# A change to a kernel

A Trainium2 kernel in raw Bass. Each change is traced through the code before it is run; then its result is given, and at the end why.

## The inputs

The reference program's inputs, by name, type and shape:

~~~text
L0_attn_hidden_states: float32 [8, 1024, 256]
L0_attn_norm_w: float32 [256]
L0_attn_norm_b: float32 [256]
L0_attn_in_proj_w: float32 [256, 1024]
L0_attn_conv_w: float32 [512, 4]
L0_attn_conv_b: float32 [512]
L0_attn_x_proj_w: float32 [512, 96]
L0_attn_dt_proj_w: float32 [64, 512]
L0_attn_dt_proj_b: float32 [512]
L0_attn_A_log: float32 [512, 16]
L0_attn_D_param: float32 [512]
L0_attn_out_proj_w: float32 [512, 256]
L0_ffn_w_gate: float32 [704, 256]
L0_ffn_w_up: float32 [704, 256]
L0_ffn_w_down: float32 [256, 704]
~~~

## The kernel

This version passes the check below. Parts that the changes do not touch are left out, as marked.

~~~python
from contextlib import ExitStack
import concourse.bass as bass
from concourse import mybir
ALU = mybir.AluOpType
ACT = mybir.ActivationFunctionType
AX_X = mybir.AxisListType.X
F32 = mybir.dt.float32
BF16 = mybir.dt.bfloat16
I32 = mybir.dt.int32
P = 128
EPS = 1e-5
QBLOCK = 16
MAGIC = 1.5 * 2.0**22
EXPONENT = 0x7F800000
BELOW_ONE = 1.0 - 2.0**-23
KNEE = 2.0**22 * 77.0 / 64.0
ROOT = (0.17 * 2.0**22) ** 0.5
def span(eng, step, first, last, body, base):
    lo = body
    rounds = (last - body - lo) // body
    for i in range(first, lo):
        step(i, base + i)
    with eng.Fori(0, rounds) as it:
        for j in range(body):
            step(lo + j, it * body + (base + lo + j))
    for i in range(lo + rounds * body, last):
        step(i, base + i)
def blocks(ap):
    return ap.rearrange("p (n b) -> p n b", b=QBLOCK)
def spread(ap):
    return ap.unsqueeze(2).to_broadcast([ap.shape[0], ap.shape[1], QBLOCK])
class Alloc:
    def __init__(self, nc, ctx, prefix):
        self.nc, self.ctx, self.prefix = nc, ctx, prefix
    def sb(self, name, shape, dt=F32):
        return self.ctx.enter_context(self.nc.sbuf_tensor(self.prefix + name, shape, dt))
    def ps(self, name, shape, dt=F32):
        return self.ctx.enter_context(self.nc.psum_tensor(self.prefix + "ps_" + name, shape, dt))
    def sem(self, name):
        return self.nc.alloc_semaphore(name=self.prefix + name)
CHUNKS = 4
SLOTS = 16
NCH = 8
NST = 16
TAPS = 4
RANK = 64
QT = 256
RING = 8
class MixerConstants:
    def __init__(self, a, D, DI, XP):
        KD = D // P
# ... lines 52 to 61 left out
        self.aneg = a.sb("a_neg", [P, DI // NCH])
# ... lines 63 to 72 left out
def prepare(nc, ctx, block, pst, w_gate, w_up, w_down, ident, wgu, wd, wgu_out, wd_out, stored, const, norm_w,
            norm_b, in_proj_w, conv_w, conv_b, x_proj_w, dt_proj_w, dt_proj_b, A_log, D_param, out_proj_w):
    F, D = w_gate.shape
    RG = 88
    NG = F // RG
    ND = D // P
    KD = -(-F // P)
    LASTK = F - (KD - 1) * P
    DI = conv_w.shape[0]
# ... lines 82 to 85 left out
    amax, scale, recip = ([a.sb(f"{name}{w}", [r.shape[0], r.shape[1] // QBLOCK]) for w, r in enumerate(raw)]
                          for name in ("amax", "scale", "recip"))
# ... lines 88 to 118 left out
    def _(sp):
        sp.dma_start(raw[0][:, :].rearrange("p (s d) -> p s d", s=NG),
                     w_gate.rearrange("(s p) d -> p s d", p=RG)).then_inc(loaded[0], 16)
        sp.dma_start(raw[1][:, :].rearrange("p (s d) -> p s d", s=NG),
                     w_up.rearrange("(s p) d -> p s d", p=RG)).then_inc(loaded[1], 16)
        sp.dma_start(raw[2][:, :].rearrange("p (s f) -> p s f", s=ND),
                     w_down.rearrange("(s p) f -> p s f", p=P)).then_inc(loaded[2], 16)
        loads = [(const.w_in[:, :, :], in_proj_w.rearrange("(k p) n -> p k n", p=P)),
                 (const.w_x[:, :, :], x_proj_w.rearrange("(c p) n -> p c n", p=P)),
                 (const.w_dt[:, :], dt_proj_w),
                 (const.w_out[:, :, :], out_proj_w.rearrange("(c p) n -> p c n", p=P)),
                 (const.cw[:, :, :], conv_w.rearrange("(c p) j -> p c j", p=P)),
                 (alog[:, :], A_log.rearrange("(g d) n -> g (d n)", d=NCH))]
        vectors = [(const.cb, conv_b), (const.dtb, dt_proj_b), (const.dpar, D_param),
                   (const.nw, norm_w), (const.nb, norm_b)]
        for to, of in loads:
            sp.dma_start(to, of).then_inc(mixer_loaded, 16)
        for to, of in vectors:
            for k in range(to.shape[1]):
                sp.dma_start(to[:, k:k + 1], of[k * P:(k + 1) * P].rearrange("(p a) -> p a", a=1))\
                  .then_inc(mixer_loaded, 16)
    @block.gpsimd
    def _(pool):
        nc.gpsimd.memset(ident[:, :], 0.0).then_inc(ident_zero, 1)
        pool.wait_ge(ident_zero, 1)
        nc.gpsimd.affine_select(out=ident[:, :], in_=ident[:, :], compare_op=ALU.not_equal, fill=1.0,
                                base=0, pattern=[[-1, P]], channel_multiplier=1).then_inc(ident_done, 1)
        G = nc.gpsimd
        def divide(w):
            pool.wait_ge(scales_done, w + 1)
            G.tensor_tensor(blocks(xn[w][:, :]), blocks(raw[w][:, :]), spread(recip[w][:, :]), ALU.mult)\
             .then_inc(divided, 1)
        divide(0)
        divide(1)
        steps = [0]
        def then(ins):
            steps[0] += 1
            ins.then_inc(const_step, 1)
            pool.wait_ge(const_step, steps[0])
        G.memset(const.mhalf[:, :], -0.5)
        G.memset(const.one_eps[:, :], 1.0 + EPS)
        G.memset(const.eps_sq[:, :], EPS * EPS)
        G.memset(const.minus[:, :], -1.0)
        G.memset(const.zeros[:, :, :], 0.0)
        G.memset(const.sel_bc[:, :, :], 0.0)
        G.memset(const.red[:, :, :, :], 0.0)
        then(G.memset(const.sel[:, :, :], 0.0))
        for i in range(4):
            for s in range(3):
                then(G.affine_select(out=const.sel[:, i, :].rearrange("p (n d) -> p n d", d=NCH),
                                     in_=const.sel[:, i, :].rearrange("p (n d) -> p n d", d=NCH),
                                     compare_op=ALU.not_equal, fill=1.0, base=-(32 * s + 8 * i),
                                     pattern=[[0, NST], [-1, NCH]], channel_multiplier=1))
        for wh in range(2):
            v = const.sel_bc[:, wh, :].rearrange("p (n d) -> p n d", d=NCH)
            then(G.affine_select(out=v, in_=v, compare_op=ALU.not_equal, fill=1.0,
                                 base=-(RANK + NST * wh), pattern=[[-1, NST], [0, NCH]], channel_multiplier=1))
        pool.wait_ge(red8_done, 1)
        for i in range(4):
            G.tensor_copy(const.red[:, i, i, :], red8[:, :])
        divide(2)
    @block.vector
    def _(dve):
        steps = [0]
        def then(ins):
            steps[0] += 1
            ins.then_inc(dve_step, 1)
            dve.wait_ge(dve_step, steps[0])
        def block_scales(w):
            m, s, r = amax[w], scale[w], recip[w]
            dve.wait_ge(loaded[w], 16)
            then(nc.vector.tensor_reduce(m[:, :], blocks(raw[w][:, :]), AX_X, ALU.max,
                                         apply_absolute_value=True))
            then(nc.vector.tensor_scalar(s[:, :], m[:, :], 1.0 / 6.0, 1e-12, ALU.mult, ALU.max))
            then(nc.vector.reciprocal(r[:, :], s[:, :]))
            nc.vector.tensor_scalar(r[:, :], r[:, :], BELOW_ONE, None, ALU.mult).then_inc(scales_done, 1)
        def to_grid(w):
            xs, es = xn[w][:, :], e[w][:, :]
            dve.wait_ge(divided, w + 1)
            then(nc.vector.tensor_scalar(es.bitcast(I32), xs.bitcast(I32), EXPONENT, None, ALU.bitwise_and))
            then(nc.vector.tensor_scalar(es, es, 1.0, None, ALU.max))
            then(nc.vector.scalar_tensor_tensor(xs, es, MAGIC, xs, ALU.mult, ALU.add))
            then(nc.vector.scalar_tensor_tensor(xs, es, MAGIC, xs, ALU.mult, ALU.subtract, reverse1=True))
            nc.vector.tensor_tensor(blocks(raw[w][:, :]), blocks(xs), spread(scale[w][:, :]), ALU.mult)\
              .then_inc(quantised, 1)
        block_scales(0)
        block_scales(1)
        to_grid(0)
        block_scales(2)
        dve.wait_ge(ident_done, 1)
        nc.vector.tensor_reduce(red8[:, :], ident[:, :].rearrange("p (n d) -> p d n", d=NCH), AX_X, ALU.add)\
          .then_inc(red8_done, 1)
        to_grid(1)
        to_grid(2)
    @block.tensor
    def _(pe):
        pe.wait_ge(ident_done, 1)
        for n, (w, src, rows, cols, dst) in enumerate(turns):
            pe.wait_ge(quantised, w + 1)
            if n >= 2:
                pe.wait_ge(kept, n - 1)
            nc.tensor.transpose(pst[0:cols, n % 2, 0:rows], src, ident[0:rows, 0:rows]).then_inc(turned, 1)
        pe.wait_ge(alog_sorted, 1)
        pe.wait_ge(kept, len(turns) - 1)
        nc.tensor.transpose(pst[:, len(turns) % 2, 0:DI // NCH], alog_nd[:, :], ident[0:DI // NCH, 0:DI // NCH])\
          .then_inc(alog_turned, 1)
    @block.scalar
    def _(act):
        for n, (w, src, rows, cols, dst) in enumerate(turns):
            if w == 1 and turns[n - 1][0] == 0:
                act.wait_ge(ident_done, 1)
                act.wait_ge(mixer_loaded, mixer_loads)
                nc.scalar.activation(alog_nd[:, :].rearrange("g (n d) -> g n d", d=NCH),
                                     alog[:, :].rearrange("g (d n) -> g n d", d=NCH), ACT.Copy)\
                  .then_inc(alog_sorted, 1)
                for c in range(CHUNKS):
                    nc.scalar.activation(const.d_diag[:, c, :], ident[:, :], ACT.Copy, scale=const.dpar[:, c:c + 1])
                    for t in range(TAPS):
                        nc.scalar.activation(const.conv_diag[:, c, t, :], ident[:, :], ACT.Copy,
                                             scale=const.cw[:, c, t:t + 1])
            act.wait_ge(turned, n + 1)
            nc.scalar.activation(dst, pst[0:cols, n % 2, 0:rows], ACT.Copy).then_inc(kept, 1)
        act.wait_ge(alog_turned, 1)
        nc.scalar.activation(const.aneg[:, :], pst[:, len(turns) % 2, 0:DI // NCH], ACT.Exp).then_inc(alog_exp, 1)
        act.wait_ge(alog_exp, 1)
        nc.scalar.activation(const.aneg[:, :], const.aneg[:, :], ACT.Copy, scale=-1.0)
        act.wait_ge(kept, len(turns))
        act.dma_start(wgu_out, wgu[:, :, :]).then_inc(stored, 16)
        act.dma_start(wd_out[:, 0:KD - 1, :], wd[:, 0:KD - 1, :]).then_inc(stored, 16)
        act.dma_start(wd_out[0:LASTK, KD - 1, :], wd[0:LASTK, KD - 1, :]).then_inc(stored, 16)
# ... lines 249 to 298 left out
def ffn(nc, ctx, block, ps_turned, call, sig, src, dst, ident, wgu, wd,
        prepared=None, stored=None, wgu_in=None, wd_in=None, dst_normed=None, const=None):
    T, D = src.shape[0] // (2 * P), src.shape[1]
    F = wgu.shape[2] // 2
    NX, NH = D // QBLOCK, F // QBLOCK
    KX, KH = D // P, -(-F // P)
    LASTK = F - (KH - 1) * P
# ... lines 306 to 340 left out
    LATE = 0 if dst_normed is None else 2
# ... lines 342 to 346 left out
    V = nc.vector
    def on(j, i, off):
        return j + off >= 0 and (not isinstance(i, int) or j + off < T)
    def load_count(t, tj):
        return 16 * (t // 8 + 1) if isinstance(t, int) else (t - tj % 8) * 2 + 16
    def store_count(t, tj, ring):
        return 16 * (t // ring + 1) if isinstance(t, int) else (t - tj % ring) * (16 // ring) + 16
    @block.sync
    def _(sp):
        def pair(dram, t):
            return dram[bass.ds(t * (2 * P), 2 * P), :].rearrange("(t p) d -> p t d", p=P)
        def step(j, i):
            if on(j, i, -2):
                sp.wait_ge(sig.y_done, i * 2 - 2)
            if on(j, i, 6):
                sp.dma_start(x[:, (j + 6) % 8, :, :], pair(src, i + (6 - base))).then_inc(sig.x_loaded[(j + 6) % 8], 16)
            if on(j, i, -2):
                sp.dma_start(pair(dst, i - (base + 2)), y[:, (j - 2) % 4, :, :]).then_inc(sig.y_stored[(j - 2) % 4], 16)
            if dst_normed is not None and on(j, i, -5):
                sp.wait_ge(sig.yn_done, i - 4)
                sp.dma_start(pair(dst_normed, i - (base + 5)), yn[:, (j - 5) % 2, :, :])                  .then_inc(sig.yn_stored[(j - 5) % 2], 16)
        step(-6, base - 6)
        step(-5, base - 5)
        if wgu_in is not None:
            sp.dma_start(wgu[:, :, :], wgu_in).then_inc(sig.w_loaded, 16)
            sp.dma_start(wd[:, 0:KH - 1, :], wd_in[:, 0:KH - 1, :]).then_inc(sig.w_loaded, 16)
            sp.dma_start(wd[0:LASTK, KH - 1, :], wd_in[0:LASTK, KH - 1, :]).then_inc(sig.w_loaded, 16)
        span(sp, step, -4, T + 2 + LATE * 3 // 2, 8, base)
        for r in range(4):
            sp.wait_ge(sig.y_stored[r], 16 * (T // 4) * (call + 1))
        if dst_normed is not None:
            for r in range(2):
                sp.wait_ge(sig.yn_stored[r], 16 * (T // 2))
        if stored is not None:
            sp.wait_ge(stored, 48)
    @block.vector
    def _(dve):
# ... lines 384 to 386 left out
        def gated(t, j, i):
            dve.wait_ge(sig.silu_done, i * 2 + (t + 1))
            if t == 0 and on(j, i, -2):
                dve.wait_ge(sig.hn_done, i - 1)
            V.tensor_tensor(h[:, j % 2, t * F:(t + 1) * F], sg[:, t, :], psG[:, F:2 * F], ALU.mult)\
             .then_inc(sig.h_done, 1)
        def result(t, j, i):
            dve.wait_ge(sig.down_done, i * 2 + (t - 3))
            if t == 0 and on(j, i, -6):
                dve.wait_ge(sig.y_stored[(j - 2) % 4], store_count(i - 6, j - 6, 4))
                if dst_normed is not None:
                    dve.wait_ge(sig.yn_done, i - 5)
            V.scalar_tensor_tensor(y[:, (j - 2) % 4, t, :], psD, 0.5, x[:, (j - 2) % 8, t, :],
                                   ALU.mult, ALU.add).then_inc(sig.y_done, 1)
        def step(j, i):
# ... lines 402 to 465 left out
            A = dst_normed is not None and on(j, i, -3)
# ... lines 467 to 491 left out
    def _(pool):
        G = nc.gpsimd
        def step(j, i):
            if on(j, i, 4):
                m, r, f = mv[:, j % 2, :, :], rstd[:, j % 2, :], shift[:, j % 2, :]
                pool.wait_ge(sig.mv_done, i + 5)
                G.tensor_tensor(m[:, :, 1], m[:, :, 1], eps[:, :], ALU.add).then_inc(sig.var_eps, 1)
                pool.wait_ge(sig.var_eps, i + 5)
                if on(j, i, 2):
                    pool.wait_ge(sig.xn_done, i + 3)
                G.tensor_tensor(r, m[:, :, 1], mhalf[:, :], ALU.pow).then_inc(sig.rstd_done, 1)
                pool.wait_ge(sig.rstd_done, i + 5)
                G.tensor_tensor(f, m[:, :, 0], r, ALU.mult).then_inc(sig.mean_scaled, 1)
                pool.wait_ge(sig.mean_scaled, i + 5)
                G.tensor_tensor(f, f, minus[:, :], ALU.mult).then_inc(sig.shift_done, 1)
            if on(j, i, -1):
                l2 = (j - 1) % 2
                pool.wait_ge(sig.hround_done, i)
                if on(j, i, -3):
                    pool.wait_ge(sig.h_turned, i * 2 - 4)
                G.tensor_tensor(blocks(hq[:, l2, :]), blocks(hn[:, l2, :]), spread(hs[:, (j - 1) % 4, :]),
                                ALU.mult).then_inc(sig.hq_done, 1)
            if on(j, i, 0):
                pool.wait_ge(sig.hr_done, i + 1)
                if on(j, i, -2):
                    pool.wait_ge(sig.hq_done, i - 1)
                G.tensor_tensor(blocks(hn[:, j % 2, :]), blocks(h[:, j % 2, :]), spread(hr[:, :]),
                                ALU.mult).then_inc(sig.hn_done, 1)
            if dst_normed is not None and on(j, i, -3):
                pool.wait_ge(sig.y_mv_done, i - 2)
                if on(j, i, -4):
                    pool.wait_ge(sig.yn_done, i - 3)
                G.tensor_tensor(yvar[:, :], ymv[:, :, 1], const.one_eps[:, :], ALU.mult).then_inc(sig.y_var_scaled, 1)
                pool.wait_ge(sig.y_var_scaled, i - 2)
                G.tensor_tensor(yvar[:, :], yvar[:, :], const.eps_sq[:, :], ALU.add).then_inc(sig.y_var_done, 1)
                pool.wait_ge(sig.y_var_done, i - 2)
                G.tensor_tensor(yrstd[:, :], yvar[:, :], const.mhalf[:, :], ALU.pow).then_inc(sig.y_rstd_done, 1)
                pool.wait_ge(sig.y_rstd_done, i - 2)
                G.tensor_tensor(yshift[:, :], ymv[:, :, 0], yrstd[:, :], ALU.mult).then_inc(sig.y_mean_scaled, 1)
                pool.wait_ge(sig.y_mean_scaled, i - 2)
                G.tensor_tensor(yshift[:, :], yshift[:, :], const.minus[:, :], ALU.mult).then_inc(sig.y_shift_done, 1)
        pool.wait_ge(sig.const_set, call + 1)
        span(pool, step, -4, T + 1 + LATE, 8, base)
    @block.scalar
    def _(act):
        A = nc.scalar
        def keep_h(t, j, i):
            act.wait_ge(sig.h_turned, i * 2 + (t - 3))
            if on(j, i, -3):
                act.wait_ge(sig.down_done, i * 2 + (t - 5))
            A.activation(hT[:, t, 0:(KH - 1) * P], psH[:, 0:(KH - 1) * P], ACT.Copy)
            A.activation(hT[0:LASTK, t, (KH - 1) * P:KH * P],
                         psH[0:LASTK, (KH - 1) * P:KH * P], ACT.Copy).then_inc(sig.hT_kept, 1)
        def keep_x(t, j, i):
            act.wait_ge(sig.x_turned, i * 2 + (t + 3))
            if t == 0 and on(j, i, -1):
                act.wait_ge(sig.gate_up_done, i * 2)
            A.activation(xT[:, (j + 1) % 2, t * D:(t + 1) * D], psX[t], ACT.Copy).then_inc(sig.xT_kept, 1)
        def silu(t, j, i):
            act.wait_ge(sig.gate_up_done, i * 2 + (t + 1))
            A.activation(sg[:, t, :], psG[:, 0:F], ACT.Silu).then_inc(sig.silu_done, 1)
        def step(j, i):
            if on(j, i, 1):
                act.wait_ge(sig.xt_done, i + 2)
                if on(j, i, 0):
                    act.wait_ge(sig.xround_done, i + 1)
                A.activation(xk[:, :], xt[:, :], ACT.Square, scale=ROOT).then_inc(sig.xk_done, 1)
            if on(j, i, -2):
                keep_h(0, j, i)
            if on(j, i, 0):
                silu(0, j, i)
            if on(j, i, -1):
                act.wait_ge(sig.hn_done, i)
                if on(j, i, -2):
                    act.wait_ge(sig.hround_done, i - 1)
                A.activation(hk[:, :], hn[:, (j - 1) % 2, :], ACT.Square, scale=ROOT).then_inc(sig.hk_done, 1)
            if on(j, i, 3):
                s2 = (j + 3) % 2
# ... lines 570 to 584 left out
            if on(j, i, 2):
                act.wait_ge(sig.xrc_done, i + 3)
                A.activation(xr[:, :], xr[:, :], ACT.Copy, scale=BELOW_ONE).then_inc(sig.xr_done, 1)
            if on(j, i, 0):
                act.wait_ge(sig.hrc_done, i + 1)
                A.activation(hr[:, :], hr[:, :], ACT.Copy, scale=BELOW_ONE).then_inc(sig.hr_done, 1)
            if dst_normed is not None and on(j, i, -4):
                act.wait_ge(sig.y_shift_done, i - 3)
# ... lines 593 to 600 left out
    def _(pe):
        M = nc.tensor.matmul
# ... lines 603 to 618 left out
        def turn_h(t, j, i):
            if t == 0:
                pe.wait_ge(sig.hq_done, i - 1)
            if t == 1 or on(j, i, -3):
                pe.wait_ge(sig.hT_kept, i * 2 + (t - 4))
            if t == 0 and on(j, i, 0):
                pe.wait_ge(sig.xT_kept, i * 2 + 2)
            for k in range(KH):
                c = min(P, F - k * P)
                ins = nc.tensor.transpose(psH[0:c, k * P:(k + 1) * P],
                                          hq[:, j % 2, t * F + k * P:t * F + k * P + c], ident[:, :])
            ins.then_inc(sig.h_turned, 1)
        def turn_x(t, j, i):
            if t == 0:
                pe.wait_ge(sig.xq_done, i + 2)
                if on(j, i, -2):
                    pe.wait_ge(sig.y_done, i * 2 - 3)
            elif on(j, i, -2):
                pe.wait_ge(sig.hT_kept, i * 2 - 2)
            for k in range(KX):
                n = t * KX + k
                ins = nc.tensor.transpose(psX[t][:, k * P:(k + 1) * P], xq[:, (j + 1) % 2, n * P:(n + 1) * P],
                                          ident[:, :])
            ins.then_inc(sig.x_turned, 1)
        def down(t, j, i):
            pe.wait_ge(sig.hT_kept, i * 2 + (t - 3))
            if on(j, i, -3) or (t == 1 and on(j, i, -2)):
                pe.wait_ge(sig.y_done, i * 2 + (t - 4))
            if t == 1 and on(j, i, 1):
                pe.wait_ge(sig.xT_kept, i * 2 + 3)
            for k in range(KH):
                c = min(P, F - k * P)
                ins = M(psD, hT[0:c, t, k * P:(k + 1) * P], wd[0:c, k, :],
                        start=(k == 0), stop=(k == KH - 1))
            ins.then_inc(sig.down_done, 1)
# ... lines 654 to 668 left out
JOBS = [(0, "D", 2), (0, "D", 3), (1, "Z", 0), (2, "Z", 1), (4, "T", 0), (5, "P", 0), (6, "P", 1), (8, "O", 0),
# ... lines 670 to 676 left out
PER_BATCH = {"T": 4, "P": 8, "C": 16, "X": 4, "B": 4, "D": 8, "Z": 8, "O": 4}
SILU_SLOTS = {13: 0, 26: 1, 37: 2, 45: 3}
LOAD_SLOTS = {0: (0, 1), 6: (2,), 15: (3,)}
LOG, ADD, SCALE = 2, 3, 4
CAST1, REST1, CAST2, CAST3 = 6, 7, 8, 9
SPREAD = 6
RES_SLOT = 50
SPREADS = 8
LATER = (0, 0, 0, 1)
STORE_SLOTS = {slot + 1: k for slot, kind, k in JOBS if kind == "O"}
GATE = 4
LEAD = 2
QUAD = 6
def round_jobs(r, n_batches, full):
    out = []
    for slot, kind, k in JOBS:
        rel = {"O": -1, "Z": 0}.get(kind, 1)
        if kind == "D" and k >= 2:
            rel = 0
        if not full:
            b = r + rel
            if b < 0 or b >= n_batches:
                continue
        out.append((slot, kind, rel, k))
    return out
def mixer(nc, src, src_normed, dst, ident, B, const):
    N, D = src.shape
    L = N // B
    DI = CHUNKS * P
    XP = const.w_x.shape[2]
    KD = D // P
    SEL = 3 * 32
    with ExitStack() as ctx:
# ... lines 710 to 713 left out
        bc = a.sb("bc", [P, 2, 2, L])
# ... lines 715 to 718 left out
        du = a.sb("delta_u", [P, L])
        parts = a.sb("parts", [P, 3, L], BF16)
        stack = a.sb("stack", [SEL, 2, 4, L], BF16)
        da = a.sb("decay", [P, SPREADS, L])
        w = a.sb("scan", [P, RING, L])
        xres = a.sb("x_residual", [P, 4, 2, D])
        ps_du = a.ps("du", [P, 2, 1024])
        ps_y = a.ps("y", [P, 1024])
        ps_job = a.ps("job", [P, 2, 512])
        delta_dram = nc.dram_tensor("delta_rows", [2, DI, L], F32, kind="Internal").ap()
        S = a.sem
        x_in = [S("x_in0"), S("x_in1")]
        made = {k: S("made_" + k) for k in "TPCXBDZO"}
        taken = {k: S("taken_" + k) for k in "TPCXBDZO"}
        hist = S("conv_history")
        silu_u = S("silu_u")
        log_done = S("log_done")
        exp_abs = S("exp_abs")
        delta_done = S("delta_done")
        du_done = S("du_done")
        cast1, rest1, cast2, cast3 = S("cast1_du"), S("rest1_du"), S("cast2_du"), S("cast3_du")
        stacked = [S(f"stacked_du{p}") for p in range(2)]
        delta_kept = S("delta_kept")
        spread_in = [S(f"delta_spread{k}") for k in range(SPREADS)]
        rep_du = S("rep_du")
        exp_done, dbu_done, scan_done, hc_done = S("exp_done"), S("dbu_done"), S("scan_done"), S("hc_done")
        y_made, yg_done = S("y_made"), S("gate_done")
        res_in, out_stored = [S(f"res_in{k}") for k in range(4)], [S(f"out_stored{k}") for k in range(4)]
        block = ctx.enter_context(nc.Block())
        def rounds(eng, program):
            for r in range(-1, B + 1):
                program(r, r, False)
        def job_list(r, full):
            before = []
            if r > -1:
                before = [(s, k, rel - 1, n) for s, k, rel, n in round_jobs(r - 1, B, False)]
            mine = round_jobs(r, B, full)
            both = before + mine
            start = len(before)
            assert start % 2 == 0
            return [(s, k, rel, n, (m % 2), both[start + m - 2][1:] if start + m >= 2 else None)
                    for m, (s, k, rel, n) in enumerate(mine)]
        def nth(kind, b, n):
            return b * PER_BATCH[kind] + (n + 1)
        def core(r, full):
            return full or 0 <= r < B
        def ahead(r, R, slot, by):
            return (r, R, slot + by) if slot + by < 64 else (r + 1, R + 1, slot + by - 64)
        def chunk_turn(b, cc):
            return b * 2 + (cc // 2 if cc % 2 == 0 else (cc + 1) // 2)
        def chunk(b, c):
            return b * CHUNKS + (c + 1)
        @block.sync
        def _(sy):
            def load_tokens(b, q, first):
                if not first:
                    sy.wait_ge(made["T"], b * 4 + (q - 1))
                sy.dma_start(xtok[:, q % 2, :, :],
                             src_normed[bass.ds(b * L + q * QT, QT), :].rearrange("(t p) d -> p t d", p=P))\
                  .then_inc(x_in[q % 2], 16)
            def restack(r, c, s):
                sy.wait_ge([cast1, cast2, cast3][s], chunk(r, c))
                for q in range(4):
                    sy.dma_start(stack[32 * s:32 * s + 32, c % 2, q, :], parts[32 * q:32 * q + 32, s, :])\
                      .then_inc(stacked[c % 2], 16)
            def keep_delta(b, par, c):
                sy.wait_ge(delta_done, chunk(b, c))
                sy.dma_start(delta_dram[par, c * P:(c + 1) * P, :], delta[:, :]).then_inc(delta_kept, 16)
            def spread_delta(r, R, slot):
                c, s = divmod(slot, SLOTS)
                n = R * 64 + (slot + 1)
                if s == 0:
                    sy.wait_ge(delta_kept, 16 * chunk(R, c))
                elif slot >= SPREADS or r > 0:
                    sy.wait_ge(scan_done, n - SPREADS + (1 if s == SLOTS - 1 else 0))
                row = c * P + 32 * (s % 4) + 8 * (s // 4)
                sy.dma_start(da[:, slot % SPREADS, :],
                             delta_dram[r % 2, row:row + NCH, :].unsqueeze(0).to_broadcast([NST, NCH, L]))\
                  .then_inc(spread_in[slot % SPREADS], 16)
            def program(r, R, full):
                for slot in range(64):
                    if full or r + 1 < B:
                        for q in LOAD_SLOTS.get(slot, ()):
                            load_tokens(R + 1, q, r == -1 and q < 2)
                    c, s = divmod(slot, SLOTS)
                    if (c < 3 and core(r, full)) or (c == 3 and (full or r + 1 < B)):
                        b, rb, cc = (R, r, c + 1) if c < 3 else (R + 1, r + 1, 0)
                        if s - LATER[c] == SCALE:
                            keep_delta(b, rb % 2, cc)
                        for part, when in enumerate((CAST1, CAST2, CAST3)):
                            if s - LATER[c] == when:
                                restack(b, cc, part)
                    rr, R2, at = ahead(r, R, slot, SPREAD)
                    if core(rr, full):
                        spread_delta(rr, R2, at)
            rounds(sy, program)
            for k in range(4):
                sy.wait_ge(out_stored[k], 16 * B)
        @block.gpsimd
        def _(pool):
            G = nc.gpsimd
            def program(r, R, full):
                nxt = full or r + 1 < B
                for slot in range(64):
                    c, s = divmod(slot, SLOTS)
                    if core(r, full):
                        pool.wait_ge(scan_done, R * 64 + (slot + 1))
                        wt = w[:, slot % RING, :]
                        G.tensor_tensor(wt, wt, bc[:, r % 2, 1, :], ALU.mult).then_inc(hc_done, 1)
                    b, cc = (R, c + 1) if c < 3 else (R + 1, 0)
                    par = (r if c < 3 else r + 1) % 2
                    if (c < 3 and core(r, full)) or (c == 3 and nxt):
                        n = chunk(b, cc)
                        if s - LATER[c] == ADD:
                            pool.wait_ge(log_done, n)
                            G.tensor_tensor(delta[:, :], delta[:, :], du[:, :], ALU.add).then_inc(delta_done, 1)
                        if s - LATER[c] == SCALE:
                            pool.wait_ge(delta_done, n)
                            pool.wait_ge(silu_u, b * 4 + 4)
                            G.tensor_tensor(du[:, :], delta[:, :], u[:, par, cc, :], ALU.mult).then_inc(du_done, 1)
                        if s - LATER[c] == REST1:
                            pool.wait_ge(cast1, n)
                            G.tensor_tensor(du[:, :], du[:, :], parts[:, 0, :], ALU.subtract).then_inc(rest1, 1)
                        if s - LATER[c] == CAST3:
                            pool.wait_ge(cast2, n)
                            G.tensor_tensor(parts[:, 2, :], du[:, :], parts[:, 1, :], ALU.subtract)\
                             .then_inc(cast3, 1)
            rounds(pool, program)
        @block.scalar
        def _(act):
            A = nc.scalar
            def take(r, full, R, kind, rel, n, bank):
                b = R + rel
                par = (r + rel) % 2
                job = ps_job[:, bank, :]
                done = nth(kind, b, n)
                if kind != "Z":
                    act.wait_ge(made[kind], done)
                if kind == "T":
                    q = n
                    if not (isinstance(b, int) and b < 2) and q == 0:
                        act.wait_ge(made["Z"], (b - 1) * 8)
                    for k in range(KD):
                        ins = A.activation(hnT[:, par, k, q * QT:(q + 1) * QT], job[:, k * QT:(k + 1) * QT],
                                           ACT.Identity, bias=const.nb[:, k:k + 1], scale=const.nw[:, k:k + 1])
                    ins.then_inc(taken[kind], 1)
                elif kind == "P":
                    q, h = divmod(n, 2)
                    if h == 0 and q > 0:
                        act.wait_ge(made["C"], b * 16 + 4 * q)
                        A.activation(xin[:, :, 0:TAPS - 1], xin[:, :, QT:QT + TAPS - 1], ACT.Copy).then_inc(hist, 1)
                        act.wait_ge(hist, b * 3 + q)
                    elif h == 0:
                        if not (isinstance(b, int) and b == 0):
                            act.wait_ge(made["C"], b * 16)
                        A.activation(xin[:, :, 0:TAPS - 1], const.zeros[:, :, :], ACT.Copy)
                    A.activation(xin[:, 2 * h:2 * h + 2, TAPS - 1:], job.rearrange("p (c t) -> p c t", c=2),
                                 ACT.Copy).then_inc(taken[kind], 1)
                elif kind == "C":
                    q, c = divmod(n, 4)
                    if c == 0 and not (isinstance(b, int) and b < 2):
                        act.wait_ge(made["O"], (b - 2) * 4 + (q + 1))
                    A.activation(u[:, par, c, q * QT:(q + 1) * QT], job[:, 0:QT], ACT.Identity,
                                 bias=const.cb[:, c:c + 1]).then_inc(taken[kind], 1)
                elif kind == "X":
                    A.activation(xp[:, par, n * QT:(n + 1) * QT], job[0:XP, 0:QT], ACT.Copy).then_inc(taken[kind], 1)
                elif kind == "B":
                    which, h = divmod(n, 2)
                    A.activation(bc[:, par, which, h * 512:(h + 1) * 512], job, ACT.Copy).then_inc(taken[kind], 1)
                elif kind == "D":
                    c, h = divmod(n, 2)
                    if h == 0 and not (isinstance(b, int) and b * CHUNKS + c == 0):
                        act.wait_ge(delta_kept, 16 * (b * CHUNKS + c))
                        act.wait_ge(cast3, b * CHUNKS + c)
                    A.activation(delta[:, h * 512:(h + 1) * 512], job, ACT.Relu, bias=const.dtb[:, c:c + 1])
                    A.activation(du[:, h * 512:(h + 1) * 512], job, ACT.Abs, bias=const.dtb[:, c:c + 1])\
                     .then_inc(taken[kind], 1)
                elif kind == "Z":
                    c, h = divmod(n, 2)
                    act.wait_ge(made[kind], done)
                    if h == 0 and not (isinstance(b, int) and b * CHUNKS + c < 2):
                        act.wait_ge(yg_done, b * CHUNKS + (c - 1))
                    A.activation(zs[:, c % 2, h * 512:(h + 1) * 512], job, ACT.Silu).then_inc(taken[kind], 1)
            def load_residual(r, R, k):
                if r > 0:
                    act.wait_ge(out_stored[k], 16 * R)
                act.dma_start(xres[:, k, :, :],
                             src[bass.ds(R * L + k * QT, QT), :].rearrange("(t p) d -> p t d", p=P))\
                  .then_inc(res_in[k], 16)
            def program(r, R, full):
                nxt = full or r + 1 < B
                jobs = job_list(r, full)
                for slot in range(64):
                    c, s = divmod(slot, SLOTS)
                    for sl, kind, rel, n, bank, _ in jobs:
                        if sl == slot and kind not in "OZ":
                            take(r, full, R, kind, rel, n, bank)
                    rr, R2, at = ahead(r, R, slot, LEAD)
                    if core(rr, full):
                        act.wait_ge(spread_in[at % SPREADS], 16 * (R2 * (64 // SPREADS) + (at // SPREADS + 1)))
                        c2, s2 = divmod(at, SLOTS)
                        qi = 16 * c2 + 4 * (s2 % 4) + s2 // 4
                        A.activation(da[:, at % SPREADS, :], da[:, at % SPREADS, :], ACT.Exp,
                                     scale=const.aneg[:, qi:qi + 1]).then_inc(exp_done, 1)
                    if (full or r >= 1) and slot in STORE_SLOTS:
                        k = STORE_SLOTS[slot]
                        act.wait_ge(taken["O"], nth("O", R - 1, k))
                        act.dma_start(dst[bass.ds((R - 1) * L + k * QT, QT), :]
                                      .rearrange("(t p) d -> p t d", p=P),
                                      xres[:, k, :, :]).then_inc(out_stored[k], 16)
                    if core(r, full) and RES_SLOT <= slot < RES_SLOT + 4:
                        load_residual(r, R, slot - RES_SLOT)
                    b, cc = (R, c + 1) if c < 3 else (R + 1, 0)
                    if (c < 3 and core(r, full)) or (c == 3 and nxt):
                        n = chunk(b, cc)
                        if s - LATER[c] == LOG:
                            act.wait_ge(taken["D"], n * 2)
                            A.activation(du[:, :], du[:, :], ACT.Exp, scale=-1.0).then_inc(exp_abs, 1)
                            act.wait_ge(exp_abs, n)
                            A.activation(du[:, :], du[:, :], ACT.Ln, bias=1.0).then_inc(log_done, 1)
                        if s - LATER[c] == CAST1:
                            act.wait_ge(du_done, n)
                            if full or r > -1:
                                act.wait_ge(stacked[(cc + 1) % 2], 16 * 12 * chunk_turn(b, cc))
                            A.activation(parts[:, 0, :], du[:, :], ACT.Copy).then_inc(cast1, 1)
                        if s - LATER[c] == CAST2:
                            act.wait_ge(rest1, n)
                            A.activation(parts[:, 1, :], du[:, :], ACT.Copy).then_inc(cast2, 1)
                    if any(k == "Z" and sl == slot and n % 2 for sl, k, _, n, _, _ in jobs):
                        for sl, kind, rel, n, bank, _ in jobs:
                            if kind == "Z" and sl in (slot, slot - 1):
                                take(r, full, R, kind, rel, n, bank)
                    for sl, kind, rel, n, bank, _ in jobs:
                        if kind == "O" and sl == slot:
                            act.wait_ge(made["O"], nth("O", R - 1, n))
                            A.activation(xres[:, n, :, :], ps_job[:, bank, :].rearrange("p (t d) -> p t d", t=2),
                                         ACT.Copy).then_inc(taken["O"], 1)
                    if nxt and slot in SILU_SLOTS:
                        q = SILU_SLOTS[slot]
                        act.wait_ge(taken["C"], (R + 1) * 16 + 4 * (q + 1))
                        v = u[:, (r + 1) % 2, :, q * QT:(q + 1) * QT]
                        A.activation(v, v, ACT.Silu).then_inc(silu_u, 1)
            rounds(act, program)
        @block.vector
        def _(dve):
            V = nc.vector
            def scan(r, R, slot):
                n = R * 64 + (slot + 1)
                dve.wait_ge(exp_done, n)
                dve.wait_ge(dbu_done, n)
                if slot >= 8 or r > 0:
                    dve.wait_ge(y_made, R * 16 + (slot - 8) // 4 + 1)
                V.tensor_tensor_scan(w[:, slot % RING, :], da[:, slot % SPREADS, :], ps_du[:, slot % 2, :], 0.0,
                                     ALU.mult, ALU.add).then_inc(scan_done, 1)
            def program(r, R, full):
                nxt = full or r + 1 < B
                for slot in range(64):
                    c, s = divmod(slot, SLOTS)
                    if core(r, full):
                        n = R * 64 + (slot + 1)
                        dve.wait_ge(rep_du, n)
                        if slot == 0:
                            dve.wait_ge(taken["B"], (R + 1) * 4)
                        V.tensor_tensor(ps_du[:, slot % 2, :], ps_du[:, slot % 2, :], bc[:, r % 2, 0, :], ALU.mult)\
                         .then_inc(dbu_done, 1)
                    gated = core(r, full) if c > 0 else (full or r >= 1)
                    b, cc = (R, c - 1) if c > 0 else (R - 1, 3)
                    par = (r if c > 0 else r - 1) % 2
                    if s == GATE and gated:
                        dve.wait_ge(y_made, chunk(b, cc) * 4)
                        dve.wait_ge(taken["Z"], chunk(b, cc) * 2)
                        V.tensor_tensor(u[:, par, cc, :], ps_y[:, :], zs[:, cc % 2, :], ALU.mult).then_inc(yg_done, 1)
                    if core(r, full):
                        scan(r, R, slot)
            rounds(dve, program)
        @block.tensor
        def _(pe):
            M = nc.tensor.matmul
            def make(r, R, kind, rel, n, bank):
# ... lines 998 to 1006 left out
                elif kind == "P":
                    q, h = divmod(n, 2)
                    pe.wait_ge(taken["T"], b * 4 + (q + 1))
                    for c in range(2):
                        for k in range(KD):
# ... lines 1012 to 1014 left out
                elif kind == "C":
                    q, c = divmod(n, 4)
                    pe.wait_ge(taken["P"], b * 8 + (2 * q + 2))
                    for t in range(TAPS):
                        ins = M(job[:, 0:QT], const.conv_diag[:, c, t, :], xin[:, c, t:t + QT],
# ... lines 1020 to 1025 left out
                elif kind == "B":
                    which, h = divmod(n, 2)
                    pe.wait_ge(taken["X"], b * 4 + 4)
                    ins = M(job, const.sel_bc[RANK:RANK + 2 * NST, which, :],
                            xp[RANK:RANK + 2 * NST, par, h * 512:(h + 1) * 512], start=True, stop=True)
                elif kind == "D":
                    c, h = divmod(n, 2)
                    pe.wait_ge(taken["X"], b * 4 + 4)
                    ins = M(job, const.w_dt[:, c * P:(c + 1) * P], xp[0:RANK, par, h * 512:(h + 1) * 512],
                            start=True, stop=True)
                elif kind == "Z":
                    c, h = divmod(n, 2)
                    pe.wait_ge(taken["T"], b * 4 + 4)
                    for k in range(KD):
                        ins = M(job, const.w_in[:, k, DI + c * P:DI + (c + 1) * P],
# ... lines 1041 to 1050 left out
            def sum_quad(r, R, m, h):
# ... lines 1052 to 1059 left out
                            w[:, (4 * m + q) % RING, h * 512:(h + 1) * 512],
                            start=(i == 0), stop=False, skip_group_check=True)
                if i == 3:
                    ins = M(y, const.d_diag[:, c, :], u[:, r % 2, c, h * 512:(h + 1) * 512],
                            start=False, stop=True, skip_group_check=True)
                if h == 1:
                    ins.then_inc(y_made, 1)
            def replicate(r, R, slot):
                c, s = divmod(slot, SLOTS)
                i, q = divmod(s, 4)
                if s == 0:
                    pe.wait_ge(stacked[c % 2], 16 * 12 * (R * 2 + (c // 2 + 1)))
                if slot > 1 or r > 0:
                    pe.wait_ge(scan_done, R * 64 + (slot - 1))
                for h in range(2):
                    ins = M(ps_du[:, slot % 2, h * 512:(h + 1) * 512], const.sel[0:SEL, i, :],
                            stack[:, c % 2, q, h * 512:(h + 1) * 512], start=True, stop=True)
                ins.then_inc(rep_du, 1)
            def program(r, R, full):
                jobs = job_list(r, full)
                for slot in range(64):
                    c, s = divmod(slot, SLOTS)
                    if slot == 0 and core(r, full):
                        replicate(r, R, 0)
                    if slot < 63 and core(r, full):
                        replicate(r, R, slot + 1)
                    for h in range(2):
                        m, late = divmod(slot - QUAD - h, 4)
                        if late == 0 and m >= 0 and core(r, full):
                            sum_quad(r, R, m, h)
                        if slot == QUAD + h - 4 and (full or r >= 1):
                            sum_quad(r - 1, R - 1, 15, h)
                    for sl, kind, rel, n, bank, prev in jobs:
                        if sl == slot:
                            if prev is not None:
                                pk, prel, pn = prev
                                pe.wait_ge(taken[pk], nth(pk, R + prel, pn))
                            make(r, R, kind, rel, n, bank)
            rounds(pe, program)
def macaron_kernel(nc, hidden, norm_w, norm_b, in_proj_w, conv_w, conv_b, x_proj_w, dt_proj_w, dt_proj_b,
                   A_log, D_param, out_proj_w, w_gate, w_up, w_down, out):
    B, L, D = hidden.shape
    F = w_gate.shape[0]
    tokens = hidden.rearrange("b l d -> (b l) d")
    result = out.rearrange("b l d -> (b l) d")
    after_ffn1 = nc.dram_tensor("after_ffn1", [B * L, D], F32, kind="Internal").ap()
    normed = nc.dram_tensor("normed_ffn1", [B * L, D], F32, kind="Internal").ap()
    after_mixer = nc.dram_tensor("after_mixer", [B * L, D], F32, kind="Internal").ap()
    with ExitStack() as ctx:
        a = Alloc(nc, ctx, "")
        ident = a.sb("ident", [P, P])
        const = MixerConstants(Alloc(nc, ctx, "mix_"), D, conv_w.shape[0], x_proj_w.shape[1])
        sig = FfnSignals(Alloc(nc, ctx, "ffn_"))
        shapes = [P, D // P, 2 * F], [P, -(-F // P), D]
        wgu_fp4 = nc.dram_tensor("w_gate_up_fp4", shapes[0], F32, kind="Internal").ap()
        wd_fp4 = nc.dram_tensor("w_down_fp4", shapes[1], F32, kind="Internal").ap()
# ... lines 1116 to 1132 left out
_INS = ["L0_attn_hidden_states", "L0_attn_norm_w", "L0_attn_norm_b", "L0_attn_in_proj_w", "L0_attn_conv_w",
        "L0_attn_conv_b", "L0_attn_x_proj_w", "L0_attn_dt_proj_w", "L0_attn_dt_proj_b", "L0_attn_A_log",
        "L0_attn_D_param", "L0_attn_out_proj_w", "L0_ffn_w_gate", "L0_ffn_w_up", "L0_ffn_w_down"]
def kernel(**inputs):
# ... lines 1137 to 1143 left out
    for name in _INS:
        a = _np.ascontiguousarray(inputs[name])
        arrays[f"in_{name}_dram"] = a
        args.append(nc.dram_tensor(f"in_{name}_dram", a.shape, _mybir.dt.from_np(a.dtype), kind="ExternalInput").ap())
    shape = inputs["L0_attn_hidden_states"].shape
    args.append(nc.dram_tensor("out_0_dram", shape, _mybir.dt.float32, kind="ExternalOutput").ap())
# ... lines 1150 to 1153 left out
~~~

## The check

Each version is built for the chip and then run in the instruction-level simulator with its race detector on. The run must end, and the outputs must be finite and agree with the reference within bounds. A version can fail by a data race, a semaphore race, a deadlock, NaN or inf, wrong values, a read of memory that it has not written, or a refusal by the build. The simulator fills memory that was never written with NaN and refuses most reads of bytes that still belong to an earlier tile.

## Change 1, to the kernel above

~~~diff
--- before.py
+++ after.py
@@ -686,6 +686,8 @@
 STORE_SLOTS = {slot + 1: k for slot, kind, k in JOBS if kind == "O"}
 GATE = 4
 LEAD = 2
+POOL_SLOTS = (3, 15)
+POOL_ROWS = 96
 QUAD = 6
 def round_jobs(r, n_batches, full):
     out = []
@@ -726,6 +728,7 @@
         ps_y = a.ps("y", [P, 1024])
         ps_job = a.ps("job", [P, 2, 512])
         delta_dram = nc.dram_tensor("delta_rows", [2, DI, L], F32, kind="Internal").ap()
+        du_dram = nc.dram_tensor("delta_u_rows", [2, P - POOL_ROWS, L], F32, kind="Internal").ap()
         S = a.sem
         x_in = [S("x_in0"), S("x_in1")]
         made = {k: S("made_" + k) for k in "TPCXBDZO"}
@@ -743,6 +746,7 @@
         rep_du = S("rep_du")
         exp_done, dbu_done, scan_done, hc_done = S("exp_done"), S("dbu_done"), S("scan_done"), S("hc_done")
         y_made, yg_done = S("y_made"), S("gate_done")
+        du_kept, du_spread, pool_dbu = S("delta_u_kept"), [S(f"delta_u_spread{k}") for k in range(2)], S("pool_dbu")
         res_in, out_stored = [S(f"res_in{k}") for k in range(4)], [S(f"out_stored{k}") for k in range(4)]
         block = ctx.enter_context(nc.Block())
         def rounds(eng, program):
@@ -768,6 +772,9 @@
             return b * 2 + (cc // 2 if cc % 2 == 0 else (cc + 1) // 2)
         def chunk(b, c):
             return b * CHUNKS + (c + 1)
+        def by_pool(R, slot):
+            c, s = divmod(slot, SLOTS)
+            return (R * CHUNKS + c) * len(POOL_SLOTS) + sum(t <= s for t in POOL_SLOTS)
         @block.sync
         def _(sy):
             def load_tokens(b, q, first):
@@ -784,6 +791,18 @@
             def keep_delta(b, par, c):
                 sy.wait_ge(delta_done, chunk(b, c))
                 sy.dma_start(delta_dram[par, c * P:(c + 1) * P, :], delta[:, :]).then_inc(delta_kept, 16)
+            def keep_du(b, c):
+                sy.wait_ge(du_done, chunk(b, c))
+                sy.dma_start(du_dram[c % 2, :, :], du[POOL_ROWS:P, :]).then_inc(du_kept, 16)
+            def spread_du(r, R, slot):
+                c, s = divmod(slot, SLOTS)
+                sy.wait_ge(du_kept, 16 * chunk(R, c))
+                if slot >= RING or r > 0:
+                    sy.wait_ge(y_made, R * 16 + (slot - RING) // 4 + 1)
+                row = 32 * (s % 4) + 8 * (s // 4) - POOL_ROWS
+                sy.dma_start(w[:, slot % RING, :],
+                             du_dram[c % 2, row:row + NCH, :].unsqueeze(0).to_broadcast([NST, NCH, L]))\
+                  .then_inc(du_spread[(by_pool(R, slot) - 1) % 2], 16)
             def spread_delta(r, R, slot):
                 c, s = divmod(slot, SLOTS)
                 n = R * 64 + (slot + 1)
@@ -805,12 +824,16 @@
                         b, rb, cc = (R, r, c + 1) if c < 3 else (R + 1, r + 1, 0)
                         if s - LATER[c] == SCALE:
                             keep_delta(b, rb % 2, cc)
+                        if s - LATER[c] == SCALE + 1:
+                            keep_du(b, cc)
                         for part, when in enumerate((CAST1, CAST2, CAST3)):
                             if s - LATER[c] == when:
                                 restack(b, cc, part)
                     rr, R2, at = ahead(r, R, slot, SPREAD)
                     if core(rr, full):
                         spread_delta(rr, R2, at)
+                    if core(r, full) and s + 3 in POOL_SLOTS:
+                        spread_du(r, R, slot + 3)
             rounds(sy, program)
             for k in range(4):
                 sy.wait_ge(out_stored[k], 16 * B)
@@ -821,6 +844,13 @@
                 nxt = full or r + 1 < B
                 for slot in range(64):
                     c, s = divmod(slot, SLOTS)
+                    if core(r, full) and s + 2 in POOL_SLOTS:
+                        n = by_pool(R, slot + 2)
+                        pool.wait_ge(du_spread[(n - 1) % 2], 16 * ((n + 1) // 2))
+                        if slot + 2 < SLOTS:
+                            pool.wait_ge(taken["B"], (R + 1) * 4)
+                        wt = w[:, (slot + 2) % RING, :]
+                        G.tensor_tensor(wt, wt, bc[:, r % 2, 0, :], ALU.mult).then_inc(pool_dbu, 1)
                     if core(r, full):
                         pool.wait_ge(scan_done, R * 64 + (slot + 1))
                         wt = w[:, slot % RING, :]
@@ -838,6 +868,7 @@
                             G.tensor_tensor(du[:, :], delta[:, :], u[:, par, cc, :], ALU.mult).then_inc(du_done, 1)
                         if s - LATER[c] == REST1:
                             pool.wait_ge(cast1, n)
+                            pool.wait_ge(du_kept, 16 * n)
                             G.tensor_tensor(du[:, :], du[:, :], parts[:, 0, :], ALU.subtract).then_inc(rest1, 1)
                         if s - LATER[c] == CAST3:
                             pool.wait_ge(cast2, n)
@@ -905,6 +936,14 @@
                 act.dma_start(xres[:, k, :, :],
                              src[bass.ds(R * L + k * QT, QT), :].rearrange("(t p) d -> p t d", p=P))\
                   .then_inc(res_in[k], 16)
+            def decay(r, R, at, c, s):
+                act.wait_ge(spread_in[at % SPREADS], 16 * (R * (64 // SPREADS) + (at // SPREADS + 1)))
+                qi = 16 * c + 4 * (s % 4) + s // 4
+                to = da[:, at % SPREADS, :]
+                if s in POOL_SLOTS:
+                    act.wait_ge(scan_done, R * 64 + (at - 1))
+                    to = ps_du[:, at % 2, :]
+                A.activation(to, da[:, at % SPREADS, :], ACT.Exp, scale=const.aneg[:, qi:qi + 1]).then_inc(exp_done, 1)
             def program(r, R, full):
                 nxt = full or r + 1 < B
                 jobs = job_list(r, full)
@@ -913,13 +952,11 @@
                     for sl, kind, rel, n, bank, _ in jobs:
                         if sl == slot and kind not in "OZ":
                             take(r, full, R, kind, rel, n, bank)
-                    rr, R2, at = ahead(r, R, slot, LEAD)
-                    if core(rr, full):
-                        act.wait_ge(spread_in[at % SPREADS], 16 * (R2 * (64 // SPREADS) + (at // SPREADS + 1)))
+                    for by in (LEAD - 1, LEAD):
+                        rr, R2, at = ahead(r, R, slot, by)
                         c2, s2 = divmod(at, SLOTS)
-                        qi = 16 * c2 + 4 * (s2 % 4) + s2 // 4
-                        A.activation(da[:, at % SPREADS, :], da[:, at % SPREADS, :], ACT.Exp,
-                                     scale=const.aneg[:, qi:qi + 1]).then_inc(exp_done, 1)
+                        if core(rr, full) and by == (LEAD - 1 if s2 in POOL_SLOTS else LEAD):
+                            decay(rr, R2, at, c2, s2)
                     if (full or r >= 1) and slot in STORE_SLOTS:
                         k = STORE_SLOTS[slot]
                         act.wait_ge(taken["O"], nth("O", R - 1, k))
@@ -965,18 +1002,23 @@
             def scan(r, R, slot):
                 n = R * 64 + (slot + 1)
                 dve.wait_ge(exp_done, n)
-                dve.wait_ge(dbu_done, n)
-                if slot >= 8 or r > 0:
-                    dve.wait_ge(y_made, R * 16 + (slot - 8) // 4 + 1)
-                V.tensor_tensor_scan(w[:, slot % RING, :], da[:, slot % SPREADS, :], ps_du[:, slot % 2, :], 0.0,
-                                     ALU.mult, ALU.add).then_inc(scan_done, 1)
+                if slot % SLOTS in POOL_SLOTS:
+                    dve.wait_ge(pool_dbu, by_pool(R, slot))
+                    state = w[:, slot % RING, :]
+                    V.tensor_tensor_scan(state, ps_du[:, slot % 2, :], state, 0.0, ALU.mult, ALU.add)\
+                     .then_inc(scan_done, 1)
+                else:
+                    dve.wait_ge(dbu_done, n - by_pool(R, slot))
+                    if slot >= 8 or r > 0:
+                        dve.wait_ge(y_made, R * 16 + (slot - 8) // 4 + 1)
+                    V.tensor_tensor_scan(w[:, slot % RING, :], da[:, slot % SPREADS, :], ps_du[:, slot % 2, :], 0.0,
+                                         ALU.mult, ALU.add).then_inc(scan_done, 1)
             def program(r, R, full):
                 nxt = full or r + 1 < B
                 for slot in range(64):
                     c, s = divmod(slot, SLOTS)
-                    if core(r, full):
-                        n = R * 64 + (slot + 1)
-                        dve.wait_ge(rep_du, n)
+                    if core(r, full) and s not in POOL_SLOTS:
+                        dve.wait_ge(rep_du, R * 64 + (slot + 1) - by_pool(R, slot))
                         if slot == 0:
                             dve.wait_ge(taken["B"], (R + 1) * 4)
                         V.tensor_tensor(ps_du[:, slot % 2, :], ps_du[:, slot % 2, :], bc[:, r % 2, 0, :], ALU.mult)\
@@ -1066,6 +1108,8 @@
                     ins.then_inc(y_made, 1)
             def replicate(r, R, slot):
                 c, s = divmod(slot, SLOTS)
+                if s in POOL_SLOTS:
+                    return
                 i, q = divmod(s, 4)
                 if s == 0:
                     pe.wait_ge(stacked[c % 2], 16 * 12 * (R * 2 + (c // 2 + 1)))
~~~

### Trace

1. Hunks in order.
- Constants: POOL_SLOTS = (3, 15), POOL_ROWS = 96.
- `du_dram` [2, 32, L] in DRAM. Semaphores `du_kept`, `du_spread` x2 and `pool_dbu`. Counter `by_pool`.
- Sync: `keep_du` (du rows 96..127 to DRAM) and `spread_du` (DRAM to `w[:, slot % 8]`), with their call sites.
- Pool: a multiply of `w` by `bc[:, r % 2, 0, :]` two slots early, and a `du_kept` wait at REST1.
- Scalar: `decay`, which for slots 3 and 15 writes `ps_du[:, at % 2, :]` one slot ahead.
- Vector: a scan branch taking ps_du and w in place; changed counts for `dbu_done` and `rep_du`.
- Tensor: `replicate` returns for those slots.

2. Do the spread rows hold the right channels? `row = 32 * (s % 4) + 8 * (s // 4) - POOL_ROWS` gives 0 at s=3 and 96+24-96=24 at s=15, so rows 0..7 and 24..31 of 32 are in bounds. The old path used `sel[:, i]` with base `-(32*s + 8*i)` over stack quarter q, which is parts row 32q+8i+d with q=s%4, i=s//4. The rows agree. The broadcast [NST, NCH, L] puts d innermost, matching `[-1, NCH]` in sel and the layout that `spread_delta` uses. At SCALE, du is delta*u in full fp32, where the old path carried a three-way bf16 split. The values match.

3. Is du intact while `keep_du` reads it? Sync waits `du_done` chunk(b,c). The next writer of du is REST1, which now has `pool.wait_ge(du_kept, 16 * n)`. CAST1 only reads. Writers for the following chunk, the "D" takes, wait `cast3`, which Pool issues after that REST1. DMA n+1 cannot be issued before du_done n+1, so only n DMAs can have fed du_kept at this wait, and 16n means all of them landed.

4. Can `du_dram[c % 2]` be overwritten under a spread? Chunk c+1 overwrites the parity of chunk c-1. The last reader is slot 15 of c-1, for which Pool waits on `du_spread` at s=13 of c-1. Pool's `du_done` for c+1 comes at s=4 of chunk c (s=5 where LATER is 1), later on Pool, and sync waits for it. Chunks alternate across batches too (3, then 0). That one is ordered.

5. Counts. by_pool(0,3)=1, by_pool(0,15)=2, by_pool(0,19)=3. `du_spread[(n-1)%2] >= 16*((n+1)//2)`: n=1 gives sem 0, 16; n=2 gives sem 1, 16; n=3 gives sem 0, 32. All are correct. Could two DMAs share one semaphore in flight? n=3 needs du_kept of chunk 1, hence Pool past s=4, after its n=1 wait. n=4 (slot 31) needs y_made 6, meaning hc of slot 23 on Pool, after the n=2 wait at slot 13. There is no overlap.

6. dbu_done and rep_du: at slot 4, 5-1=4, for slots 0,1,2,4. At slot 16 it is 17-2=15-2+2=15, and slots 0..16 without 3 and 15 number 15. At slot 63 the scan uses pool_dbu 8. In round 1, slot 0 expects 65-8=57, which is 56+1. The counts hold.

7. Is `w` free when `spread_du` writes it? Slot 15 waits y_made (7)//4+1=2, quad 1, slots 4..7. Slot 19 waits 3, quad 2, which holds 11. Slot 3 with R=1 waits 16+(-5)//4+1=15, quad 14 of the previous round, which holds slot 59. For r=0 slot 3 nothing has used w[3] yet. The y_made wait that the new scan branch drops is therefore carried by sync, through du_spread, to Pool, through pool_dbu, to Vector. sum_quad's body is partly left out; only its printed y_made increment is relied on.

8. Banks. `ps_du` is [P, 2, 1024] fp32, two banks per half. decay(3) writes half 1 after `scan_done >= R*64 + 2`, so scan 1 has finished with it. replicate(5), next on half 1, waits `scan_done >= 4`, so scan 3 has read it. For 15: decay waits 14 (scan 13), and replicate(17) waits 16 (scan 15). replicate(4) uses the other half. Is a bank conflict left? The Trainium skill's page on PSUM makes a conflict depend on the same bank and quadrant, and the halves never share a bank. The ScalarE write is fp32, which that page permits; the scan has one PSUM input, so the limit of one is kept.

9. Exp order. At act slot 2, by=1 gives at=3 (pool slot), then by=2 gives at=4; at slot 1, by=2 gives 3 and is skipped. The order stays 0,1,2,3,4, so `exp_done >= n` still names slot n. At r=-1, slot 62 starts slot 0 of round 0. da for slot 3 is now last read by the exp; spread_delta(11) waits scan 3, which waited on exp_done 4.

10. In-place scan: out and in1 are the same w addresses, element for element. Each element is read before its result is written, with no shifted overlap. A two-tensor scan has no half-splitting mode to reorder it: the Trainium skill's VectorE page ties the split to a single source.

11. Deadlock? Sync slot 0 issues spread_delta(6) first, then waits for quad 14, made at tensor slot 63 of the previous round. That needs scans up to 61 or so and Pool's hc 59, all fed by earlier sync work. Sync slot 12 waits for quad 1, at tensor slot 11, which needs scan 10 and act slots up to 11; act slot 11 needs da 13, issued at sync slot 7.

12. Sync slot 5 waits du_done from Pool slot 4, which needs scan 4, hence scan 3, hence Pool slot 1 and sync slot 0. All are earlier. Scan 15 needs Pool slot 13, which needs sync slot 12; neither needs scan 14 or later.

13. Act now blocks at slot 2 on scan 1 and at slot 14 on scan 13. Scan 13 needs rep 13 at tensor slot 12, whose prior jobs need act takes only up to slot 11. Could a gate's "Z" be taken too late? Gate 36 lies between act's new waits at 34 (scan 33) and 46 (scan 45). Act slot 42 already needed da 44, hence scan 36, so the Z take must precede 42. Most of JOBS is left out, but this bound comes from printed lines.

14. bc row 0 is now read by Pool. The first read follows `taken["B"]`, since 3 and 15 are below SLOTS. Later chunks follow in Pool's order. Overwriting the same parity comes two batches on. By then those reads have passed pool_dbu and scan_done, on which the tensor stream waits in replicate before those B jobs.

15. Build: no SBUF or PSUM tensor is added, only `du_dram` in DRAM and four semaphores. Pool operands are all SBUF. The DMA shapes of `spread_du` repeat `spread_delta`. Pool's in-place multiply stays on each core's own partitions.

16. No fault is found. The riskiest new access is the DMA into a live ring slot of `w`, closed by `sy.wait_ge(y_made, R * 16 + (slot - RING) // 4 + 1)`. Next is ScalarE's write to ps_du, closed by `act.wait_ge(scan_done, R * 64 + (at - 1))`. The forecast is a pass.

Verdict before the run: it passes the check (chance of passing: 87 in 100).

### Result

The version passed the check. It also gave the right result on a Trainium2 chip.

## Why change 1 passed

A near version failed with a semaphore race:

~~~text
SemaphoreRace: SP (I-5520) increments semaphore 223:mix_delta_u_spread from 32 to 48 and is not ordered after Pool (I-7356)'s wait for it >= 32, which can be met by SP (I-5507) (incremented it to 32) and also by this update: on hardware the wait may pass after either.
~~~

From that version to this one:

~~~diff
--- before.py
+++ after.py
@@ -747,5 +747,5 @@
         exp_done, dbu_done, scan_done, hc_done = S("exp_done"), S("dbu_done"), S("scan_done"), S("hc_done")
         y_made, yg_done = S("y_made"), S("gate_done")
-        du_kept, du_spread, pool_dbu = S("delta_u_kept"), S("delta_u_spread"), S("pool_dbu")
+        du_kept, du_spread, pool_dbu = S("delta_u_kept"), [S(f"delta_u_spread{k}") for k in range(2)], S("pool_dbu")
         res_in, out_stored = [S(f"res_in{k}") for k in range(4)], [S(f"out_stored{k}") for k in range(4)]
         block = ctx.enter_context(nc.Block())
@@ -803,5 +803,5 @@
                 sy.dma_start(w[:, slot % RING, :],
                              du_dram[c % 2, row:row + NCH, :].unsqueeze(0).to_broadcast([NST, NCH, L]))\
-                  .then_inc(du_spread, 16)
+                  .then_inc(du_spread[(by_pool(R, slot) - 1) % 2], 16)
             def spread_delta(r, R, slot):
                 c, s = divmod(slot, SLOTS)
@@ -847,5 +847,5 @@
                     if core(r, full) and s + 2 in POOL_SLOTS:
                         n = by_pool(R, slot + 2)
-                        pool.wait_ge(du_spread, 16 * n)
+                        pool.wait_ge(du_spread[(n - 1) % 2], 16 * ((n + 1) // 2))
                         if slot + 2 < SLOTS:
                             pool.wait_ge(taken["B"], (R + 1) * 4)
~~~

The easiest place to break was Pool's wait for the DMA into `w`. In the near version every spread raised one semaphore and Pool waited `16 * n`. The message prints a wait for >= 32 and an increment from 32 to 48: n=2 (slot 15) and likely n=3 (slot 19) of the first round.

Pool's n=2 wait stands at its slot 13. Sync issues spread 19 at its slot 16, after `y_made` 3, that is quad 2 (slots 8 to 11). The printed waits on that path reach scan 14 at most, and scan 14 needs nothing from Pool's slot 13. So spread 19 could add to the count before Pool had waited for spread 15, and nothing on that path orders it after spread 15's own increments. The rule is in the message, and the Trainium skill's DMA page gives the same hazard for two DMAs in flight on one semaphore.

`du_spread[(by_pool(R, slot) - 1) % 2]` with `16 * ((n + 1) // 2)` separates the neighbours. On semaphore 1, n=4 (slot 31) waits `y_made` 6. Tensor issues quad 5's last half at slot 27, after `replicate` waited for scan 26. Scan 19 lies before that and waits `pool_dbu` 3, which Pool reaches only after its n=2 wait. On semaphore 0, n=3 needs chunk 1's `du_kept`, hence Pool's slot 4, past the n=1 wait at slot 1.

The trace in hindsight. The forecast was right. Step 5 decided it: it asked "Could two DMAs share one semaphore in flight?" and tested n=3 against n=1 and n=4 against n=2, the pairs that the two semaphores leave. Its n=4 argument, "meaning hc of slot 23 on Pool", and step 7's quad order rest on `sum_quad`, partly left out; for step 5 the scan waits in `replicate` and `pool_dbu` give the order on printed lines. Step 16 ranked the ring-slot write and the `ps_du` write above this semaphore, though the near version failed here. The simulator pass settles the deadlock doubts of steps 11 to 13 for that run, and the separate chip run gave the right result.

To carry over. When a change adds a stream of DMAs whose next transfer can be issued before the consumer has waited for the last, check that each DMA is ordered after the consumer's previous wait on the same semaphore, or after the increments which that wait counted; alternating two semaphores suffices only if the transfer two later is so ordered.
